# A change to a kernel

A Trainium2 kernel in raw Bass. Each change is traced through the code before it is run; then its result is given, and at the end why.

## The inputs

The reference program's inputs, by name, type and shape:

~~~text
x: float32 [32, 56, 256]
ctx_2048: float32 [32, 1500, 256]
g_xattn: float32 [1]
g_ffn: float32 [1]
L0_xattn_Wq: float32 [256, 256]
L0_xattn_Wk: float32 [256, 256]
L0_xattn_Wv: float32 [256, 256]
L0_ffn_W_gate: float32 [16, 256]
L0_ffn_W_qkv: float32 [768, 256]
~~~

## The kernel

This version passes the check below. Parts that the changes do not touch are left out, as marked.

~~~python
from contextlib import ExitStack
import concourse.bass as bass
from concourse import mybir
F32 = mybir.dt.float32
F32R = mybir.dt.float32r
F16 = mybir.dt.float16
BF16 = mybir.dt.bfloat16
ALU = mybir.AluOpType
ACT = mybir.ActivationFunctionType
AX = mybir.AxisListType
P = 128
B, N, D = 32, 56, 256
M = 1500
H, DH = 32, 8
FH, FD = 16, 16
TILES = 12
MT = M // TILES
PAIRS = B // 2
HALF = 64
IC = D // P
G = 8
TRI = (H + 2) // 3
VW = DH + 1
PAIR_TILES = 2 * TILES
AHEAD_P, AHEAD_T = 3, 5
VB = 6
LN_EPS, RMS_EPS = 1e-5, 1e-6
MASKED = -3.0e38
def gated_attention_kernel(nc, x, ctx_in, g_xattn, g_ffn, wq, wk, wv, w_gate, w_qkv, out):
    with ExitStack() as stack:
        def sb(name, shape, dt=F32):
            return stack.enter_context(nc.sbuf_tensor(name, shape, dt))
        def psum(name, shape):
            return stack.enter_context(nc.psum_tensor(name, shape, F32))
        def sem(name):
            return stack.enter_context(nc.semaphore(name))
        S = psum("S", [P, 4, 512])
        PV = psum("PV", [P, 512])
        Y = psum("Y", [P, 512])
        XC = psum("XC", [P, 512])
        XK = psum("XK", [P, 512])
        x_ctx = XC[:, 0:256].rearrange("p (c m) -> p c m", c=IC)
        x_key = XK[:, 0:256].bitcast(F16).rearrange("p (c m) -> p c m", c=4)
        ident = sb("ident", [P, P])
        ident16 = sb("ident16", [P, P], F16)
# ... lines 46 to 50 left out
        gates = sb("gates", [P, 2])
        tg = sb("tg", [P, 2])
        wn_kv = sb("wn_kv", [P, 2, 2, D])
        wn_q = sb("wn_q", [P, 2, D])
        wn_qkv = sb("wn_qkv", [P, 6, D])
        wn_g = sb("wn_g", [FH, D])
        w_hi = sb("w_hi", [P, IC, 2, H, DH], F32R)
        w_lo = sb("w_lo", [P, IC, 2, H, DH], F32R)
        wq_t = sb("wq_t", [P, IC, D])
        wqkv_t = sb("wqkv_t", [P, IC, 3 * D])
        wg_t = sb("wg_t", [P, IC, FH])
        xs = sb("xs", [P, PAIRS, D])
        q_t = sb("q_t", [P, G, PAIRS + 1, P], F16)
        CH = 4
# ... lines 65 to 69 left out
        nt = sb("nt", [P, CH * H])
        xn = sb("xn", [P, CH, D])
        xn_t = sb("xn_t", [P, CH, IC, P])
        q_sb = sb("q_sb", [P, CH * H, DH])
        q_sq = sb("q_sq", [P, CH * H, DH])
        q_ms = sb("q_ms", [P, CH * H])
        q_ln = sb("q_ln", [P, CH * H])
        q_r = sb("q_r", [P, CH * H])
        q4 = sb("q4", [P, CH, G, 4, 32], F16)
        cx = sb("cx", [P, 2, TILES, D])
        cth = sb("cth", [P, 2, IC, P], F32R)
        ctl = sb("ctl", [P, 2, IC, P], F32R)
        v9 = sb("v9", [P, VB, 33 * VW + 8])
# ... lines 83 to 98 left out
        kt = sb("kt", [P, G, P], F16)
        q_bd = sb("q_bd", [P, 2, G, 4, N], F16)
        prob = sb("prob", [P, 2, H * N])
        pvs = sb("pvs", [P, 504])
        got = sb("got", [P, H * VW])
        rden = sb("rden", [P, H])
        att = sb("att", [P, H, DH])
# ... lines 106 to 123 left out
        vs_bd = sb("vs_bd", [P, 2, 2, 2, FD + 1])
        smax = sb("smax", [P, FH])
        sdif = sb("sdif", [P, FH, N])
        pr = sb("pr", [P, FH, HALF])
        pt = sb("pt", [P, 8, P])
        ry = sb("ry", [P, FH])
        yo = sb("yo", [P, FH, FD])
        s_mem, s_id, s_const, s_ld, s_wt, s_wc, s_tanh = map(sem, (
            "s_mem", "s_id", "s_const", "s_ld", "s_wt", "s_wc", "s_tanh"))
        s_vz = sem("s_vz")
        s_dc = sem("s_dc")
        ln_stat, ln_agg, ln_ve, ln_ln, ln_r0, ln_x = map(sem, (
            "ln_stat", "ln_agg", "ln_ve", "ln_ln", "ln_r0", "ln_x"))
        nw = sem("nw")
        q_tr, q_te, q_mm, q_cp, q_sqd, q_msd, q_lnd, q_r0, q_hat, q_hi, q_lo, q_t4, q_done = map(sem, (
            "q_tr", "q_te", "q_mm", "q_cp", "q_sqd", "q_msd", "q_lnd", "q_r0", "q_hat", "q_hi", "q_lo", "q_t4",
            "q_done"))
        ctx_loaded = [sem("ctx_loaded0"), sem("ctx_loaded1")]
        t1_done, cth_ready, ctl_ready, proj_done, sq_done, ms_done, me_done, kln_done, r0_done = map(sem, (
            "t1_done", "cth_ready", "ctl_ready", "proj_done", "sq_done", "ms_done", "me_done", "kln_done",
# ... lines 144 to 147 left out
        sca_done, scb_done, expa_done, expb_done, qbd_ready = map(sem, (
            "sca_done", "scb_done", "expa_done", "expb_done", "qbd_ready"))
# ... lines 150 to 158 left out
        def ffn_steps(eng, step):
            for u in range(-4, 2):
                step(u, u)
            with eng.Fori(0, (PAIRS - 6) // 2) as i:
                U = eng.snap(i * 2)
                for u in (2, 3):
                    step(u, U + u)
            for u in range(PAIRS - 4, PAIRS):
                step(u, u)
        def is_tile(t):
            return 0 <= t < PAIRS
        def ffn_store(sp):
            with sp.Fori(0, PAIRS) as t:
                sp.wait_ge(f_out, t + 1)
                for j in range(2):
                    sp.dma_start(out[bass.ds(t * 2 + j, 1)].rearrange("o n d -> (o n) d"),
                                 xs[HALF * j:HALF * j + N, bass.ds(t, 1)].rearrange("p o d -> p (o d)")
                                 ).then_inc(f_stored, 16)
            sp.wait_ge(f_stored, 16 * B)
        def ffn_gpsimd(pool):
            def build_k(T):
                pool.wait_ge(f_kst, T + 1)
                nc.gpsimd.tensor_tensor(
                    ks_bd[:], ks_t[:].rearrange("p (j o k) -> p j o k", j=2, o=1)[:, :, :, 0:N]
                    .broadcast_to((P, 2, 8, N)),
                    mask8[:].rearrange("p (j h o) -> p j h o", j=1, o=1).broadcast_to((P, 2, 8, N)), ALU.mult
                ).then_inc(f_ksb, 1)
            with pool.Fori(0, PAIRS) as t:
                build_k(t)
        def norm_estimate(act, which):
            act.wait_ge(ln_ve, which + 1)
            nc.scalar.activation(vln[:, which], ve[:, which], ACT.Ln).then_inc(ln_ln, 1)
            act.wait_ge(ln_ln, which + 1)
            nc.scalar.activation(rst[:, which], vln[:, which], ACT.Exp, scale=-0.5).then_inc(ln_r0, 1)
        def newton_step(dve, y, arg, tmp, base):
            nc.vector.tensor_tensor(tmp, y, y, ALU.mult).then_inc(nw, 1)
            dve.wait_ge(nw, base + 1)
            nc.vector.scalar_tensor_tensor(tmp, tmp, -0.5, arg, ALU.mult, ALU.mult).then_inc(nw, 1)
            dve.wait_ge(nw, base + 2)
            nc.vector.scalar_tensor_tensor(y, tmp, 1.5, y, ALU.add, ALU.mult).then_inc(nw, 1)
            dve.wait_ge(nw, base + 3)
        def layer_norm(dve, which, nw_base):
            for t in range(PAIRS):
                dve.wait_ge(ln_stat, which * PAIRS + t + 1)
                nc.vector.bn_aggr(mv[:, which, t], stats[:, which, t]).then_inc(ln_agg, 1)
            dve.wait_ge(ln_agg, (which + 1) * PAIRS)
            nc.vector.tensor_scalar(ve[:, which], mv[:, which, :, 1], LN_EPS, None, ALU.add).then_inc(ln_ve, 1)
            dve.wait_ge(ln_r0, which + 1)
            newton_step(dve, rst[:, which], ve[:, which], nt[:, 0:PAIRS], nw_base)
        def normed(dst, which, t):
            tile = bass.ds(t, 1)
            return nc.vector.tensor_scalar(
                dst, xs[:, tile].rearrange("p o d -> p (o d)"), mv[:, which, tile, 0], rst[:, which, tile],
                ALU.subtract, ALU.mult)
        def ffn_scalar(act):
            norm_estimate(act, 1)
            def gate_exp(T):
                act.wait_ge(f_gdif, T + 1)
                nc.scalar.activation(gexp[:], gdif[:], ACT.Exp, accum_out=gsum[:]).then_inc(f_gexp, 1)
            def x_out(T):
                act.wait_ge(f_t1, T + 1)
                nc.scalar.copy(xt2[:], x_ctx).then_inc(f_xt, 1)
            def probs_out(T):
                act.wait_ge(f_t3, T + 1)
                nc.scalar.copy(pt[:].rearrange("p (a h) q -> p a (h q)", a=2), S[:, 2:4]).then_inc(f_pt, 1)
            def values(t, T):
                act.wait_ge(f_vs, T + 1)
                for j in range(2):
                    for h in range(2):
                        tail = nc.scalar.copy(vs_bd[HALF * h:HALF * h + HALF, t % 2, j, h, 0:FD],
                                              vsh[HALF * j:HALF * j + HALF, t % 2])
                tail.then_inc(f_vsb, 1)
            def k_out(t, T):
                act.wait_ge(f_t2, T + 1)
                if t > 0:
                    act.wait_ge(f_ksb, T)
                nc.scalar.copy(ks_t[:], XC[:, 256:384]).then_inc(f_kst, 1)
            def score_exp(T):
                act.wait_ge(f_sdif, T + 1)
                nc.scalar.activation(pr[:, :, 0:N], sdif[:], ACT.Exp, scale=FD ** -0.5).then_inc(f_exp, 1)
            def q_out(t, T):
                act.wait_ge(f_q, T + 1)
                nc.scalar.copy(qt2[:, t % 2], XK[:, 0:256].rearrange("p (c m) -> p c m", c=2)).then_inc(f_qt, 1)
            def step(u, U):
                if is_tile(u + 3):
                    x_out(U + 3)
                if is_tile(u):
                    probs_out(U)
                if is_tile(u + 2):
                    k_out(u + 2, U + 2)
                if is_tile(u + 1):
                    values(u + 1, U + 1)
                    score_exp(U + 1)
                if is_tile(u + 3):
                    q_out(u + 3, U + 3)
                    gate_exp(U + 3)
            ffn_steps(act, step)
        def ffn_vector(dve):
            layer_norm(dve, 1, 3 + 3 * CH)
            def row(T):
                return xs[:, bass.ds(T, 1)].rearrange("p o d -> p (o d)")
# ... lines 260 to 289 left out
            def centre(t, T):
                scores = S[:, 0:2, 0:8 * N].rearrange("p c (h k) -> p c h k", h=8)
                dve.wait_ge(f_att, T + 1)
                nc.vector.tensor_reduce(smax[:].rearrange("p (c h) -> p c h", c=2), scores, AX.X, ALU.max
                                        ).then_inc(f_smax, 1)
                dve.wait_ge(f_smax, T + 1)
                if t > 0:
                    dve.wait_ge(f_exp, T)
                nc.vector.tensor_tensor(sdif[:].rearrange("p (c h) k -> p c h k", c=2), scores,
                                        smax[:].rearrange("p (c h o) -> p c h o", c=2, o=1)
                                        .broadcast_to((P, 2, 8, N)), ALU.subtract).then_inc(f_sdif, 1)
            def finish(T):
                got = PV[:, 0:FH * (FD + 1)].rearrange("p (h c) -> p h c", c=FD + 1)
                dve.wait_ge(f_y, T + 1)
                nc.vector.reciprocal(ry[:], got[:, :, FD]).then_inc(f_ry, 1)
                dve.wait_ge(f_ry, T * 2 + 1)
                nc.vector.tensor_tensor(yo[:], got[:, :, 0:FD], ry[:].rearrange("p (h o) -> p h o", o=1)
                                        .broadcast_to((P, FH, FD)), ALU.mult).then_inc(f_ry, 1)
                dve.wait_ge(f_ry, T * 2 + 2)
                nc.vector.tensor_tensor(row(T), row(T), yo[:].rearrange("p h d -> p (h d)"), ALU.add
                                        ).then_inc(f_out, 1)
            def step(u, U):
                if is_tile(u + 1):
                    centre(u + 1, U + 1)
                if is_tile(u + 4):
                    if u + 4 > 0:
                        dve.wait_ge(f_t1, U + 4)
                    normed(xn2[:], 1, U + 4).then_inc(f_xn, 1)
                if is_tile(u + 3):
                    gate(u + 3, U + 3)
                if is_tile(u):
                    finish(U)
# ... lines 322 to 325 left out
            def x_transpose(T):
                pe.wait_ge(f_xn, T + 1)
                for c in range(IC):
                    tail = nc.tensor.transpose(x_ctx[:, c], xn2[:, c * P:c * P + P], ident[:])
                tail.then_inc(f_t1, 1)
# ... lines 331 to 346 left out
            def k_transpose(t, T):
                pe.wait_ge(f_rep, T + 1)
                if t + 1 < PAIRS:
                    pe.wait_ge(f_xt, T + 2)
                nc.tensor.transpose(XC[:, 256:384], ks_rep[:].rearrange("p h d -> p (h d)"), ident[:]
                                    ).then_inc(f_t2, 1)
# ... lines 353 to 368 left out
            def prob_transpose(t, T):
                pe.wait_ge(f_exp, T + 1)
                for h in range(8):
                    tail = nc.tensor.transpose(S[:, 2 + h // 4, (h % 4) * P:(h % 4 + 1) * P],
                                               pr[:, 2 * h:2 * h + 2].rearrange("p a k -> p (a k)"), ident[:])
                tail.then_inc(f_t3, 1)
            def weigh2(t, T):
                pe.wait_ge(f_pt, T + 1)
                pe.wait_ge(f_vsb, T + 1)
                if t > 0:
                    pe.wait_ge(f_out, T)
                for h in range(8):
                    for j in range(2):
                        tail = nc.tensor.matmul(
                            PV[HALF * j:HALF * j + HALF, h * 2 * (FD + 1):(h + 1) * 2 * (FD + 1)],
                            pt[:, h, HALF * j:HALF * j + HALF], vs_bd[:, t % 2, j].rearrange("p h d -> p (h d)"),
                            start=True, stop=True)
                tail.then_inc(f_y, 1)
# ... lines 387 to 398 left out
                    weigh2(u, U)
            ffn_steps(pe, step)
        block = stack.enter_context(nc.Block())
        N_LOADS = 9
        @block.sync
        def _(sp):
            sp.wait_ge(s_mem, 1)
            for j in range(2):
                sp.dma_start(xs[HALF * j:HALF * j + N], x.rearrange("(p j) n d -> j n p d", j=2)[j]).then_inc(s_ld, 16)
            sp.dma_start(wn_q[:], wq.rearrange("(r p) i -> p r i", p=P)).then_inc(s_ld, 16)
            sp.dma_start(wn_kv[:, 0], wk.rearrange("(r p) i -> p r i", p=P)).then_inc(s_ld, 16)
            sp.dma_start(wn_kv[:, 1], wv.rearrange("(r p) i -> p r i", p=P)).then_inc(s_ld, 16)
            sp.dma_start(wn_qkv[:], w_qkv.rearrange("(r p) i -> p r i", p=P)).then_inc(s_ld, 16)
            sp.dma_start(wn_g[:], w_gate).then_inc(s_ld, 16)
            sp.dma_start(gates[:, 0:1], g_xattn.rearrange("(o a) -> o a", o=1).broadcast_to((P, 1))).then_inc(s_ld, 16)
            sp.dma_start(gates[:, 1:2], g_ffn.rearrange("(o a) -> o a", o=1).broadcast_to((P, 1))).then_inc(s_ld, 16)
            rows = ctx_in.rearrange("b (p t) d -> b p t d", t=TILES)
            for b in range(2):
                sp.dma_start(cx[0:MT, b], rows[b]).then_inc(ctx_loaded[b], 16)
            with sp.Fori(0, PAIRS - 1) as pair:
                for b in range(2):
                    sp.wait_ge(t1_done, pair * PAIR_TILES + TILES * (b + 1))
                    sp.dma_start(cx[0:MT, b], rows[bass.ds(pair * 2 + (2 + b), 1)].rearrange("o p t d -> (o p) t d")
                                 ).then_inc(ctx_loaded[b], 16)
            sp.wait_ge(t1_done, B * TILES - TILES)
            sp.dma_start(cx[0:MT, 0], rows[0]).then_inc(ctx_loaded[0], 16)
            ffn_store(sp)
        @block.gpsimd
        def _(pool):
            nc.gpsimd.memset(c_eps[:], RMS_EPS)
            nc.gpsimd.memset(c_half[:], -0.5)
            nc.gpsimd.memset(c_three[:], 1.5)
            nc.gpsimd.memset(ident[:], 0.0).then_inc(s_id, 1)
            pool.wait_ge(s_id, 1)
            nc.gpsimd.affine_select(out=ident[:], in_=ident[:], compare_op=ALU.not_equal, fill=1.0, base=0,
                                    pattern=[[-1, P]], channel_multiplier=1).then_inc(s_id, 1)
            nc.gpsimd.memset(causal[:], 0.0).then_inc(s_id, 1)
            pool.wait_ge(s_id, 3)
            nc.gpsimd.affine_select(out=causal[:], in_=causal[:], compare_op=ALU.is_ge, fill=MASKED, base=0,
                                    pattern=[[1, HALF]], channel_multiplier=-1).then_inc(s_id, 1)
            def build_q(par, pair):
                src = q_t[:, :, bass.ds(pair, 1), HALF * par:HALF * par + N]
                nc.gpsimd.tensor_tensor(
                    q_bd[:, par], src.rearrange("p g o n -> p g o n").broadcast_to((P, G, 4, N)),
                    mask_q[:].rearrange("p (o h) n -> p o h n", o=1).broadcast_to((P, G, 4, N)),
                    ALU.mult).then_inc(qbd_ready, 1)
            def keys_rsqrt(T, k):
                pool.wait_ge(ms_done, T + 1)
                nc.gpsimd.tensor_tensor(kme[:, k % 2], kms[:, k % 2], c_eps[:], ALU.add).then_inc(me_done, 1)
                pool.wait_ge(me_done, T + 1)
                pool.wait_ge(r0_done, T + 1)
                nc.gpsimd.tensor_tensor(kmh[:], kme[:, k % 2], c_half[:], ALU.mult)
                nc.gpsimd.tensor_tensor(kn1[:], kr0[:, k % 2], kr0[:, k % 2], ALU.mult).then_inc(newton, 1)
                pool.wait_ge(newton, T * 4 + 1)
                nc.gpsimd.tensor_tensor(kn2[:], kn1[:], kmh[:], ALU.mult).then_inc(newton, 1)
                pool.wait_ge(newton, T * 4 + 2)
                nc.gpsimd.tensor_tensor(kn3[:], kn2[:], c_three[:], ALU.add).then_inc(newton, 1)
                pool.wait_ge(newton, T * 4 + 3)
                nc.gpsimd.tensor_tensor(kr[:, k % 2], kn3[:], kr0[:, k % 2], ALU.mult).then_inc(newton, 1)
            pool.wait_ge(s_const, 1)
            pool.wait_ge(q_done, CH)
            build_q(0, 0)
            for k in range(AHEAD_P + 1):
                keys_rsqrt(k, k)
            with pool.Fori(0, PAIRS) as pair:
                T0 = pool.snap(pair * PAIR_TILES)
                for k in range(1, PAIR_TILES + 1):
                    keys_rsqrt(T0 + (k + AHEAD_P), k + AHEAD_P)
                    if k % TILES == 2:
                        par = k // TILES
                        build_q(1 - par, pair + par)
            ffn_gpsimd(pool)
        @block.scalar
        def _(act):
            act.wait_ge(s_ld, 16 * N_LOADS)
            nc.scalar.activation(tg[:], gates[:], ACT.Tanh).then_inc(s_tanh, 1)
            nc.scalar.preload_act_table_set("natural_log_exp_and_others")
            act.wait_ge(s_wt, 1)
            nc.scalar.copy(wq_t[:].rearrange("p c (r o) -> p c r o", r=2),
                           S[:, 2].rearrange("p (c r o) -> p c r o", c=IC, r=2)).then_inc(s_wc, 1)
            for n, bank in enumerate((S[:, 3], Y, XK)):
                nc.scalar.copy(wqkv_t[:, :, n * 256:n * 256 + 256].rearrange("p c (r o) -> p c r o", r=2),
                               bank[:].rearrange("p (c r o) -> p c r o", c=IC, r=2)).then_inc(s_wc, 1)
            nc.scalar.copy(wg_t[:], XC[:, 0:IC * FH].rearrange("p (c o) -> p c o", c=IC)).then_inc(s_wc, 1)
            norm_estimate(act, 0)
            with act.Fori(0, CH) as c:
                act.wait_ge(q_tr, c + 1)
                nc.scalar.copy(xn_t[:].rearrange("p (a u) c m -> p a (u c m)", a=2), S[:, 0:2]).then_inc(q_te, 1)
                act.wait_ge(q_mm, c + 1)
                nc.scalar.activation(q_sq[:].rearrange("p (a h) d -> p a (h d)", a=2), S[:, 2:4], ACT.Square,
                                     scale=DH ** -0.5).then_inc(q_sqd, 1)
                nc.scalar.copy(q_sb[:].rearrange("p (a h) d -> p a (h d)", a=2), S[:, 2:4]).then_inc(q_cp, 1)
                act.wait_ge(q_msd, c + 1)
                nc.scalar.activation(q_ln[:], q_ms[:], ACT.Ln).then_inc(q_lnd, 1)
                act.wait_ge(q_lnd, c + 1)
                nc.scalar.activation(q_r[:], q_ln[:], ACT.Exp, scale=-0.5).then_inc(q_r0, 1)
            def drain_projection(T, k):
                act.wait_ge(proj_done, T + 1)
                nc.scalar.copy(v9[:, k % VB, 0:H * VW].rearrange("p (h c) -> p h c", c=VW)[:, :, 0:DH],
                               Y[:, 256:512].rearrange("p (h d) -> p h d", d=DH))
                y_keys = Y[:, 0:256].rearrange("p (h d) -> p h d", d=DH)
                nc.scalar.activation(ksq[:, k % 2], y_keys, ACT.Square, scale=DH ** -0.5).then_inc(sq_done, 1)
                if k >= 2:
                    act.wait_ge(khat_done, T - 1)
                nc.scalar.copy(kc[:, k % 2], y_keys).then_inc(y_free, 1)
            def context_hi(T, k):
                act.wait_ge(t1_done, T + 1)
                nc.scalar.copy(cth[:, k % 2], x_ctx).then_inc(cth_ready, 1)
            def keys_estimate(T, k):
                act.wait_ge(me_done, T + 1)
                nc.scalar.activation(kln[:, k % 2], kme[:, k % 2], ACT.Ln).then_inc(kln_done, 1)
                act.wait_ge(kln_done, T + 1)
                nc.scalar.activation(kr0[:, k % 2], kln[:, k % 2], ACT.Exp, scale=-0.5).then_inc(r0_done, 1)
            def exps(T, k, half, scores, done):
                act.wait_ge(scores, T + 1)
                dst = prob[0:MT, k % 2, half * 896:half * 896 + 896].rearrange("p (a n) -> p a n", a=2)
                nc.scalar.activation(dst, S[0:MT, 2 * half:2 * half + 2, 0:448], ACT.Exp,
                                     scale=DH ** -0.5).then_inc(done, 1)
            act.wait_ge(q_cp, CH)
            nc.scalar.copy(kln[:, 0], q_ln[:, 0:H]).then_inc(expa_done, 1)
            nc.scalar.copy(kln[:, 1], q_ln[:, 0:H]).then_inc(expb_done, 1)
            context_hi(0, 0)
            for k in range(AHEAD_P):
# ... lines 522 to 525 left out
            def act_step(T, k, pair):
                drain_projection(T + 3, k + 3)
                if k and k % TILES == 0:
                    act.wait_ge(pv_done, pair * 2 + k // TILES)
                    nc.scalar.copy(pvs[:], PV[:, 0:504]).then_inc(pvs_ready, 1)
                exps(T, k, 0, sca_done, expa_done)
                context_hi(T + 5, k + 5)
                exps(T, k, 1, scb_done, expb_done)
                keys_estimate(T + 3, k + 3)
                if k and k % TILES == 0:
                    rows = slice(HALF * (k // TILES - 1), HALF * (k // TILES - 1) + N)
                    act.wait_ge(sel_done, pair * 2 + k // TILES)
                    nc.scalar.copy(got[rows], PV[rows, 0:H * VW]).then_inc(pv_free, 1)
            act_step(0, 0, 0)
            with act.Fori(0, PAIRS) as pair:
# ... lines 541 to 543 left out
            ffn_scalar(act)
        @block.vector
        def _(dve):
            nc.vector.memset(xs[:], 0.0)
            nc.vector.memset(cx[96:P], 0.0).then_inc(s_mem, 1)
            nc.vector.memset(v9[:], 1.0)
            nc.vector.memset(q_t[:, :, PAIRS], 0.0)
            nc.vector.memset(pr[:], 0.0)
            nc.vector.memset(vs_bd[:], 0.0).then_inc(s_vz, 1)
            dve.wait_ge(s_vz, 1)
            for h in range(2):
                nc.vector.memset(vs_bd[HALF * h:HALF * h + HALF, :, :, h, FD], 1.0)
            for h in range(FH):
                nc.vector.memset(first[:, h:h + 1], float(FH - h))
            dve.wait_ge(s_id, 4)
            nc.vector.tensor_copy(ident16[:], ident[:])
            nc.vector.tensor_reduce(mask4[:], ident[:].rearrange("p (q h d) -> p h q d", q=4, h=4), AX.XY,
                                    ALU.add).then_inc(s_dc, 1)
            nc.vector.tensor_reduce(mask8[:], ident[:].rearrange("p (h d) -> p h d", h=8), AX.X, ALU.add)
            nc.vector.tensor_copy(spread[:], ident[0:HALF, 0:N].rearrange("p (o k) -> p o k", o=1)
                                  .broadcast_to((HALF, 8, N)))
            dve.wait_ge(s_dc, 1)
            nc.vector.tensor_copy(mask_q[:], mask4[:].rearrange("p (h o) -> p h o", o=1).broadcast_to((P, 4, N))
                                  ).then_inc(s_const, 1)
            dve.wait_ge(s_wt, 1)
            for w in range(2):
                for c in range(IC):
                    for r in range(2):
# ... lines 572 to 575 left out
            for w in range(2):
                for c in range(IC):
                    for r in range(2):
                        src = S[:, w].rearrange("p (c r h d e) -> p c r e h d", c=IC, r=2, h=8, d=DH)[:, c, r]
                        at = w * 16 + r * 8
                        nc.vector.tensor_tensor(w_lo[:, c, :, at:at + 8], src,
                                                w_hi[:, c, :, at:at + 8].bitcast(F32), ALU.subtract
                                                ).then_inc(s_wc, 1)
            dve.wait_ge(s_ld, 16 * N_LOADS)
            for t in range(PAIRS):
                nc.vector.bn_stats(stats[:, 0, t], xs[:, t]).then_inc(ln_stat, 1)
            layer_norm(dve, 0, 0)
            with dve.Fori(0, CH) as c:
                for u in range(CH):
                    normed(xn[:, u], 0, c * CH + u).then_inc(ln_x, 1)
                dve.wait_ge(q_sqd, c + 1)
                nc.vector.tensor_reduce(q_ms[:], q_sq[:], AX.X, ALU.add).then_inc(q_hat, 1)
                dve.wait_ge(q_hat, c * 3 + 1)
                nc.vector.tensor_scalar(q_ms[:], q_ms[:], RMS_EPS, None, ALU.add).then_inc(q_msd, 1)
                dve.wait_ge(q_r0, c + 1)
                newton_step(dve, q_r[:], q_ms[:], nt[:], c * 3 + 3)
                dve.wait_ge(q_cp, c + 1)
                nc.vector.tensor_tensor(q_sb[:], q_sb[:], q_r[:].rearrange("p (h o) -> p h o", o=1)
                                        .broadcast_to((P, CH * H, DH)), ALU.mult).then_inc(q_hat, 1)
                dve.wait_ge(q_hat, c * 3 + 2)
                hat = q_sb[:].rearrange("p (g o h) d -> p g o (h d)", o=1, h=4).broadcast_to((P, CH * G, 2, 32))
                q4v = q4[:].rearrange("p u g a r -> p (u g) a r")
                nc.vector.tensor_copy(q4v[:, :, 0:2], hat).then_inc(q_hat, 1)
                dve.wait_ge(q_hat, c * 3 + 3)
                nc.vector.tensor_tensor(q4v[:, :, 2:4], hat, q4v[:, :, 0:2], ALU.subtract).then_inc(q_lo, 1)
                dve.wait_ge(q_t4, c + 1)
                for u, bank in enumerate((XC, Y, XK, PV)):
                    tail = nc.vector.tensor_copy(q_t[:, :, bass.ds(c * CH + u, 1)].rearrange("p g o m -> p g (o m)"),
                                                 bank[:].bitcast(F16).rearrange("p (g m) -> p g m", g=G))
                tail.then_inc(q_done, 1)
            def context_lo(T, k):
                dve.wait_ge(cth_ready, T + 1)
                nc.vector.tensor_tensor(ctl[:, k % 2], x_ctx, cth[:, k % 2].bitcast(F32), ALU.subtract
                                        ).then_inc(ctl_ready, 1)
            def keys_ms(T, k):
                dve.wait_ge(sq_done, T + 1)
                nc.vector.tensor_reduce(kms[:, k % 2], ksq[:, k % 2], AX.X, ALU.add).then_inc(ms_done, 1)
            def keys_norm(T, k):
                dve.wait_ge(newton, T * 4 + 4)
                nc.vector.tensor_tensor(khat[:], kc[:, k % 2],
                                        kr[:, k % 2].rearrange("p (h o) -> p h o", o=1).broadcast_to((P, H, DH)),
                                        ALU.mult).then_inc(khat_done, 1)
            hat = khat[:].rearrange("p (g h) d -> p g (h d)", h=4)
            def keys_hi(T, k):
                dve.wait_ge(khat_done, T + 1)
                nc.vector.tensor_copy(kp[:, k % 2, :, 0], hat).then_inc(hi_done, 1)
            def keys_lo(T, k):
                dve.wait_ge(hi_done, T + 1)
                nc.vector.tensor_tensor(kp[:, k % 2, :, 1], hat, kp[:, k % 2, :, 0], ALU.subtract
                                        ).then_inc(lo_done, 1)
            def keys_spread(T, k):
                dve.wait_ge(t2_done, T + 1)
                for odd in range(2):
                    for dst in range(2):
                        tail = nc.vector.tensor_copy(
                            kt[HALF * dst:HALF * dst + HALF].rearrange("p (c o) m -> p c o m", o=2)[:, :, odd],
                            x_key[HALF * odd:HALF * odd + HALF])
                tail.then_inc(kt_ready, 1)
# ... lines 639 to 657 left out
            def dve_step(T, k, pair):
                keys_ms(T + 3, k + 3)
                keys_spread(T + 1, k + 1)
                keys_norm(T + 2, k + 2)
                context_lo(T + 5, k + 5)
                keys_hi(T + 2, k + 2)
                keys_lo(T + 2, k + 2)
                if k and k % TILES == 0:
                    normalise(k // TILES - 1, pair)
# ... lines 667 to 685 left out
        @block.tensor
        def _(pe):
            pe.wait_ge(s_id, 4)
            pe.wait_ge(s_ld, 16 * N_LOADS)
            for w in range(2):
                for c in range(IC):
                    for r in range(2):
                        nc.tensor.transpose(S[:, w, (c * 2 + r) * P:(c * 2 + r + 1) * P],
                                            wn_kv[:, w, r, c * P:c * P + P], ident[:])
            for c in range(IC):
                for r in range(2):
                    nc.tensor.transpose(S[:, 2, (c * 2 + r) * P:(c * 2 + r + 1) * P], wn_q[:, r, c * P:c * P + P],
# ... lines 698 to 703 left out
            for c in range(IC):
                tail = nc.tensor.transpose(XC[:, c * FH:c * FH + FH], wn_g[:, c * P:c * P + P], ident[0:FH, 0:FH])
            tail.then_inc(s_wt, 1)
            pe.wait_ge(s_wc, 13)
            with pe.Fori(0, CH) as c:
                pe.wait_ge(ln_x, c * CH + CH)
                for u in range(CH):
                    for k in range(IC):
                        tail = nc.tensor.transpose(S[:, u // 2, ((u % 2) * IC + k) * P:((u % 2) * IC + k + 1) * P],
                                                   xn[:, u, k * P:k * P + P], ident[:])
                tail.then_inc(q_tr, 1)
                pe.wait_ge(q_te, c + 1)
                for u in range(CH):
                    for k in range(IC):
                        tail = nc.tensor.matmul(S[:, 2 + u // 2, (u % 2) * D:(u % 2) * D + D], xn_t[:, u, k],
                                                wq_t[:, k], start=(k == 0), stop=(k == IC - 1))
                tail.then_inc(q_mm, 1)
                pe.wait_ge(q_lo, c + 1)
                for u, bank in enumerate((XC, Y, XK, PV)):
                    for g in range(G):
                        tail = nc.tensor.transpose(bank[:].bitcast(F16)[:, g * P:g * P + P],
                                                   q4[:, u, g].rearrange("p a r -> p (a r)"), ident16[:])
                tail.then_inc(q_t4, 1)
                pe.wait_ge(q_done, c + 1)
            def context_transpose(T, k):
                tile = k % TILES
                for c in range(IC):
                    tail = nc.tensor.transpose(x_ctx[:, c], cx[:, (k // TILES) % 2, tile, c * P:c * P + P], ident[:])
                tail.then_inc(t1_done, 1)
            def project(k):
                steps = [(a, w, c) for a, w in ((cth, w_hi), (cth, w_lo), (ctl, w_hi)) for c in range(IC)]
                for n, (a, w, c) in enumerate(steps):
                    tail = nc.tensor.matmul(Y[:], a[:, k % 2, c], w[:, c].rearrange("p e h d -> p (e h d)"),
                                            start=(n == 0), stop=(n == len(steps) - 1))
                tail.then_inc(proj_done, 1)
            def key_transpose(T, k):
                for c in range(4):
                    tail = nc.tensor.transpose(x_key[:, c], kp[:, k % 2, 2 * c:2 * c + 2].rearrange(
                        "p g a r -> p (g a r)"), ident16[:])
                tail.then_inc(t2_done, 1)
            def score(par, half, done):
                for g in range(4 * half, 4 * half + 4):
                    tail = nc.tensor.matmul(S[:, g // 2, (g % 2) * 4 * N:(g % 2 + 1) * 4 * N], kt[:, g],
                                            q_bd[:, par, g].rearrange("p h n -> p (h n)"), start=True, stop=True)
                tail.then_inc(done, 1)
# ... lines 749 to 760 left out
            def select(par):
                for slot in range(3):
                    for a in range(3):
                        dst = PV[HALF * par:HALF * par + N, 0:36 * VW].rearrange("p (s i a c) -> p s a i c", s=3, i=4,
                                                                                a=3)[:, slot, a]
                        tail = nc.tensor.matmul(
                            dst, pvs[:, slot * 3 * N + a * N:slot * 3 * N + a * N + N],
                            ident[:].rearrange("p (i r) -> p i r", r=32)[:, :, a * VW:a * VW + VW],
                            start=True, stop=True)
                tail.then_inc(sel_done, 1)
            pe.wait_ge(ctx_loaded[0], 16)
            context_transpose(0, 0)
            for k in range(AHEAD_P):
                pe.wait_ge(ctl_ready, k + 1)
# ... lines 775 to 816 left out
_INS = ["x", "ctx_2048", "g_xattn", "g_ffn", "L0_xattn_Wq", "L0_xattn_Wk", "L0_xattn_Wv", "L0_ffn_W_gate",
        "L0_ffn_W_qkv"]
def kernel(**inputs):
# ... lines 820 to 825 left out
    for name in _INS:
        a = _np.ascontiguousarray(inputs[name])
        arrays[f"in_{name}_dram"] = a
        args.append(nc.dram_tensor(f"in_{name}_dram", a.shape, _mybir.dt.from_np(a.dtype), kind="ExternalInput").ap())
    args.append(nc.dram_tensor("out_0_dram", (B, N, D), _mybir.dt.float32, kind="ExternalOutput").ap())
# ... lines 831 to 834 left out
~~~

## The check

Each version is built for the chip and then run in the instruction-level simulator with its race detector on. The run must end, and the outputs must be finite and agree with the reference within bounds. A version can fail by a data race, a semaphore race, a deadlock, NaN or inf, wrong values, a read of memory that it has not written, or a refusal by the build. The simulator fills memory that was never written with NaN and refuses most reads of bytes that still belong to an earlier tile. The race detector takes semaphore waits and drains, with what follows from them, as order. Queue order serves between TensorE's matmuls and transposes, except in the row-tile case below; on another engine it does not order a compute instruction's write after an earlier compute instruction's read, whatever the distance. It also counts as data races, when nothing orders them, two engines on one PSUM bank and 32-partition quadrant, reads included; two matmuls from different row tiles of one tiling mode into one bank and quadrant; and two Pool instructions in which different Q7 cores both read or both write the same 16 partitions, the cores being counted from each operand's start partition. A wait on an engine's compute instruction covers its earlier compute instructions. Most reads of SBUF or PSUM bytes last written under another tensor's name are refused, padding included.

## Change 1, to the kernel above

~~~diff
--- before.py
+++ after.py
@@ -70,12 +70,11 @@
         nt = sb("nt", [P, CH * H])
         xn = sb("xn", [P, CH, D])
         xn_t = sb("xn_t", [P, CH, IC, P])
-        q_sb = sb("q_sb", [P, CH * H, DH])
-        q_sq = sb("q_sq", [P, CH * H, DH])
+        q_sb = sb("q_sb", [P, 2, CH * H, DH])
         q_ms = sb("q_ms", [P, CH * H])
         q_ln = sb("q_ln", [P, CH * H])
         q_r = sb("q_r", [P, CH * H])
-        q4 = sb("q4", [P, CH, G, 4, 32], F16)
+        q4 = sb("q4", [P, CH * G, 4, 32], F16)
         cx = sb("cx", [P, 2, TILES, D])
         cth = sb("cth", [P, 2, IC, P], F32R)
         ctl = sb("ctl", [P, 2, IC, P], F32R)
@@ -99,6 +98,7 @@
         kt = sb("kt", [P, G, P], F16)
         q_bd = sb("q_bd", [P, 2, G, 4, N], F16)
         prob = sb("prob", [P, 2, H * N])
+        q_sq = prob[:, 0, 0:CH * H * DH].rearrange("p (h d) -> p h d", d=DH)
         pvs = sb("pvs", [P, 504])
         got = sb("got", [P, H * VW])
         rden = sb("rden", [P, H])
@@ -128,16 +128,16 @@
         pt = sb("pt", [P, 8, P])
         ry = sb("ry", [P, FH])
         yo = sb("yo", [P, FH, FD])
-        s_mem, s_id, s_const, s_ld, s_wt, s_wc, s_tanh = map(sem, (
-            "s_mem", "s_id", "s_const", "s_ld", "s_wt", "s_wc", "s_tanh"))
-        s_vz = sem("s_vz")
+        ld_kv, ld_w, ld_gates, ld_x, ld_pad = map(sem, ("ld_kv", "ld_w", "ld_gates", "ld_x", "ld_pad"))
+        s_fill, s_id, s_const, s_wkv, s_wt, s_wc, s_tanh = map(sem, (
+            "s_fill", "s_id", "s_const", "s_wkv", "s_wt", "s_wc", "s_tanh"))
         s_dc = sem("s_dc")
         ln_stat, ln_agg, ln_ve, ln_ln, ln_r0, ln_x = map(sem, (
             "ln_stat", "ln_agg", "ln_ve", "ln_ln", "ln_r0", "ln_x"))
         nw = sem("nw")
-        q_tr, q_te, q_mm, q_cp, q_sqd, q_msd, q_lnd, q_r0, q_hat, q_hi, q_lo, q_t4, q_done = map(sem, (
-            "q_tr", "q_te", "q_mm", "q_cp", "q_sqd", "q_msd", "q_lnd", "q_r0", "q_hat", "q_hi", "q_lo", "q_t4",
-            "q_done"))
+        q_tr, q_te, q_mm, q_cp, q_sqd, q_msd, q_lnd, q_r0, q_red, q_hat, q_hi, q_lo1, q_lo, q_t4, q_done = map(sem, (
+            "q_tr", "q_te", "q_mm", "q_cp", "q_sqd", "q_msd", "q_lnd", "q_r0", "q_red", "q_hat", "q_hi", "q_lo1", "q_lo",
+            "q_t4", "q_done"))
         ctx_loaded = [sem("ctx_loaded0"), sem("ctx_loaded1")]
         t1_done, cth_ready, ctl_ready, proj_done, sq_done, ms_done, me_done, kln_done, r0_done = map(sem, (
             "t1_done", "cth_ready", "ctl_ready", "proj_done", "sq_done", "ms_done", "me_done", "kln_done",
@@ -399,21 +399,24 @@
                     weigh2(u, U)
             ffn_steps(pe, step)
         block = stack.enter_context(nc.Block())
-        N_LOADS = 9
         @block.sync
         def _(sp):
-            sp.wait_ge(s_mem, 1)
+            sp.dma_start(wn_kv[:, 0], wk.rearrange("(r p) i -> p r i", p=P)).then_inc(ld_kv, 16)
+            sp.dma_start(wn_kv[:, 1], wv.rearrange("(r p) i -> p r i", p=P)).then_inc(ld_kv, 16)
+            sp.dma_start(wn_q[:], wq.rearrange("(r p) i -> p r i", p=P)).then_inc(ld_w, 16)
+            sp.dma_start(wn_qkv[:], w_qkv.rearrange("(r p) i -> p r i", p=P)).then_inc(ld_w, 16)
+            sp.dma_start(wn_g[:], w_gate).then_inc(ld_w, 16)
+            sp.dma_start(gates[:, 0:1], g_xattn.rearrange("(o a) -> o a", o=1).broadcast_to((P, 1))
+                         ).then_inc(ld_gates, 16)
+            sp.dma_start(gates[:, 1:2], g_ffn.rearrange("(o a) -> o a", o=1).broadcast_to((P, 1))
+                         ).then_inc(ld_gates, 16)
             for j in range(2):
-                sp.dma_start(xs[HALF * j:HALF * j + N], x.rearrange("(p j) n d -> j n p d", j=2)[j]).then_inc(s_ld, 16)
-            sp.dma_start(wn_q[:], wq.rearrange("(r p) i -> p r i", p=P)).then_inc(s_ld, 16)
-            sp.dma_start(wn_kv[:, 0], wk.rearrange("(r p) i -> p r i", p=P)).then_inc(s_ld, 16)
-            sp.dma_start(wn_kv[:, 1], wv.rearrange("(r p) i -> p r i", p=P)).then_inc(s_ld, 16)
-            sp.dma_start(wn_qkv[:], w_qkv.rearrange("(r p) i -> p r i", p=P)).then_inc(s_ld, 16)
-            sp.dma_start(wn_g[:], w_gate).then_inc(s_ld, 16)
-            sp.dma_start(gates[:, 0:1], g_xattn.rearrange("(o a) -> o a", o=1).broadcast_to((P, 1))).then_inc(s_ld, 16)
-            sp.dma_start(gates[:, 1:2], g_ffn.rearrange("(o a) -> o a", o=1).broadcast_to((P, 1))).then_inc(s_ld, 16)
+                batch = x.rearrange("(p j) n d -> j n p d", j=2)[j]
+                sp.dma_start(xs[HALF * j:HALF * j + N], batch).then_inc(ld_x, 16)
+                sp.dma_start(xs[HALF * j + N:HALF * j + HALF], batch[0:HALF - N]).then_inc(ld_x, 16)
             rows = ctx_in.rearrange("b (p t) d -> b p t d", t=TILES)
             for b in range(2):
+                sp.dma_start(cx[MT:P, b], rows[b, 0:P - MT]).then_inc(ld_pad, 16)
                 sp.dma_start(cx[0:MT, b], rows[b]).then_inc(ctx_loaded[b], 16)
             with sp.Fori(0, PAIRS - 1) as pair:
                 for b in range(2):
@@ -436,6 +439,14 @@
             pool.wait_ge(s_id, 3)
             nc.gpsimd.affine_select(out=causal[:], in_=causal[:], compare_op=ALU.is_ge, fill=MASKED, base=0,
                                     pattern=[[1, HALF]], channel_multiplier=-1).then_inc(s_id, 1)
+            nc.gpsimd.memset(v9[:], 1.0)
+            nc.gpsimd.memset(q_t[:, :, PAIRS], 0.0)
+            nc.gpsimd.memset(pr[:], 0.0)
+            nc.gpsimd.memset(vs_bd[:], 0.0).then_inc(s_fill, 1)
+            pool.wait_ge(s_fill, 1)
+            for h in range(2):
+                tail = nc.gpsimd.memset(vs_bd[HALF * h:HALF * h + HALF, :, :, h, FD], 1.0)
+            tail.then_inc(s_fill, 1)
             def build_q(par, pair):
                 src = q_t[:, :, bass.ds(pair, 1), HALF * par:HALF * par + N]
                 nc.gpsimd.tensor_tensor(
@@ -470,7 +481,7 @@
             ffn_gpsimd(pool)
         @block.scalar
         def _(act):
-            act.wait_ge(s_ld, 16 * N_LOADS)
+            act.wait_ge(ld_gates, 32)
             nc.scalar.activation(tg[:], gates[:], ACT.Tanh).then_inc(s_tanh, 1)
             nc.scalar.preload_act_table_set("natural_log_exp_and_others")
             act.wait_ge(s_wt, 1)
@@ -481,17 +492,29 @@
                                bank[:].rearrange("p (c r o) -> p c r o", c=IC, r=2)).then_inc(s_wc, 1)
             nc.scalar.copy(wg_t[:], XC[:, 0:IC * FH].rearrange("p (c o) -> p c o", c=IC)).then_inc(s_wc, 1)
             norm_estimate(act, 0)
-            with act.Fori(0, CH) as c:
-                act.wait_ge(q_tr, c + 1)
-                nc.scalar.copy(xn_t[:].rearrange("p (a u) c m -> p a (u c m)", a=2), S[:, 0:2]).then_inc(q_te, 1)
-                act.wait_ge(q_mm, c + 1)
-                nc.scalar.activation(q_sq[:].rearrange("p (a h) d -> p a (h d)", a=2), S[:, 2:4], ACT.Square,
-                                     scale=DH ** -0.5).then_inc(q_sqd, 1)
-                nc.scalar.copy(q_sb[:].rearrange("p (a h) d -> p a (h d)", a=2), S[:, 2:4]).then_inc(q_cp, 1)
-                act.wait_ge(q_msd, c + 1)
-                nc.scalar.activation(q_ln[:], q_ms[:], ACT.Ln).then_inc(q_lnd, 1)
-                act.wait_ge(q_lnd, c + 1)
-                nc.scalar.activation(q_r[:], q_ln[:], ACT.Exp, scale=-0.5).then_inc(q_r0, 1)
+            for c in range(CH + 1):
+                if c < CH:
+                    act.wait_ge(q_tr, c + 1)
+                    nc.scalar.copy(xn_t[:].rearrange("p (a u) c m -> p a (u c m)", a=2), S[:, 0:2]).then_inc(q_te, 1)
+                if c > 0:
+                    act.wait_ge(q_msd, c)
+                    nc.scalar.activation(q_ln[:], q_ms[:], ACT.Ln).then_inc(q_lnd, 1)
+                    act.wait_ge(q_lnd, c)
+                    nc.scalar.activation(q_r[:], q_ln[:], ACT.Exp, scale=-0.5).then_inc(q_r0, 1)
+                if c < CH:
+                    act.wait_ge(q_mm, c + 1)
+                    if c > 0:
+                        act.wait_ge(q_red, c)
+                    nc.scalar.activation(q_sq.rearrange("p (a h) d -> p a (h d)", a=2), S[:, 2:4], ACT.Square,
+                                         scale=DH ** -0.5).then_inc(q_sqd, 1)
+                    nc.scalar.copy(q_sb[:, c % 2].rearrange("p (a h) d -> p a (h d)", a=2), S[:, 2:4]
+                                   ).then_inc(q_cp, 1)
+                if c > 0:
+                    act.wait_ge(q_t4, c)
+                    for u, bank in enumerate((XC, Y, XK, PV)):
+                        tail = nc.scalar.copy(q_t[:, :, (c - 1) * CH + u],
+                                              bank[:].bitcast(F16).rearrange("p (g m) -> p g m", g=G))
+                    tail.then_inc(q_done, 1)
             def drain_projection(T, k):
                 act.wait_ge(proj_done, T + 1)
                 nc.scalar.copy(v9[:, k % VB, 0:H * VW].rearrange("p (h c) -> p h c", c=VW)[:, :, 0:DH],
@@ -514,7 +537,7 @@
                 dst = prob[0:MT, k % 2, half * 896:half * 896 + 896].rearrange("p (a n) -> p a n", a=2)
                 nc.scalar.activation(dst, S[0:MT, 2 * half:2 * half + 2, 0:448], ACT.Exp,
                                      scale=DH ** -0.5).then_inc(done, 1)
-            act.wait_ge(q_cp, CH)
+            act.wait_ge(s_fill, 2)
             nc.scalar.copy(kln[:, 0], q_ln[:, 0:H]).then_inc(expa_done, 1)
             nc.scalar.copy(kln[:, 1], q_ln[:, 0:H]).then_inc(expb_done, 1)
             context_hi(0, 0)
@@ -544,15 +567,6 @@
             ffn_scalar(act)
         @block.vector
         def _(dve):
-            nc.vector.memset(xs[:], 0.0)
-            nc.vector.memset(cx[96:P], 0.0).then_inc(s_mem, 1)
-            nc.vector.memset(v9[:], 1.0)
-            nc.vector.memset(q_t[:, :, PAIRS], 0.0)
-            nc.vector.memset(pr[:], 0.0)
-            nc.vector.memset(vs_bd[:], 0.0).then_inc(s_vz, 1)
-            dve.wait_ge(s_vz, 1)
-            for h in range(2):
-                nc.vector.memset(vs_bd[HALF * h:HALF * h + HALF, :, :, h, FD], 1.0)
             for h in range(FH):
                 nc.vector.memset(first[:, h:h + 1], float(FH - h))
             dve.wait_ge(s_id, 4)
@@ -565,7 +579,7 @@
             dve.wait_ge(s_dc, 1)
             nc.vector.tensor_copy(mask_q[:], mask4[:].rearrange("p (h o) -> p h o", o=1).broadcast_to((P, 4, N))
                                   ).then_inc(s_const, 1)
-            dve.wait_ge(s_wt, 1)
+            dve.wait_ge(s_wkv, 1)
             for w in range(2):
                 for c in range(IC):
                     for r in range(2):
@@ -581,33 +595,37 @@
                         nc.vector.tensor_tensor(w_lo[:, c, :, at:at + 8], src,
                                                 w_hi[:, c, :, at:at + 8].bitcast(F32), ALU.subtract
                                                 ).then_inc(s_wc, 1)
-            dve.wait_ge(s_ld, 16 * N_LOADS)
+            dve.wait_ge(ld_x, 64)
             for t in range(PAIRS):
                 nc.vector.bn_stats(stats[:, 0, t], xs[:, t]).then_inc(ln_stat, 1)
             layer_norm(dve, 0, 0)
-            with dve.Fori(0, CH) as c:
-                for u in range(CH):
-                    normed(xn[:, u], 0, c * CH + u).then_inc(ln_x, 1)
-                dve.wait_ge(q_sqd, c + 1)
-                nc.vector.tensor_reduce(q_ms[:], q_sq[:], AX.X, ALU.add).then_inc(q_hat, 1)
-                dve.wait_ge(q_hat, c * 3 + 1)
-                nc.vector.tensor_scalar(q_ms[:], q_ms[:], RMS_EPS, None, ALU.add).then_inc(q_msd, 1)
-                dve.wait_ge(q_r0, c + 1)
-                newton_step(dve, q_r[:], q_ms[:], nt[:], c * 3 + 3)
-                dve.wait_ge(q_cp, c + 1)
-                nc.vector.tensor_tensor(q_sb[:], q_sb[:], q_r[:].rearrange("p (h o) -> p h o", o=1)
-                                        .broadcast_to((P, CH * H, DH)), ALU.mult).then_inc(q_hat, 1)
-                dve.wait_ge(q_hat, c * 3 + 2)
-                hat = q_sb[:].rearrange("p (g o h) d -> p g o (h d)", o=1, h=4).broadcast_to((P, CH * G, 2, 32))
-                q4v = q4[:].rearrange("p u g a r -> p (u g) a r")
-                nc.vector.tensor_copy(q4v[:, :, 0:2], hat).then_inc(q_hat, 1)
-                dve.wait_ge(q_hat, c * 3 + 3)
-                nc.vector.tensor_tensor(q4v[:, :, 2:4], hat, q4v[:, :, 0:2], ALU.subtract).then_inc(q_lo, 1)
-                dve.wait_ge(q_t4, c + 1)
-                for u, bank in enumerate((XC, Y, XK, PV)):
-                    tail = nc.vector.tensor_copy(q_t[:, :, bass.ds(c * CH + u, 1)].rearrange("p g o m -> p g (o m)"),
-                                                 bank[:].bitcast(F16).rearrange("p (g m) -> p g m", g=G))
-                tail.then_inc(q_done, 1)
+            for c in range(CH + 1):
+                if c < CH:
+                    if c > 0:
+                        dve.wait_ge(q_tr, c)
+                    for u in range(CH):
+                        tail = normed(xn[:, u], 0, c * CH + u)
+                    tail.then_inc(ln_x, 1)
+                if c > 0:
+                    dve.wait_ge(q_sqd, c)
+                    nc.vector.tensor_reduce(q_ms[:], q_sq, AX.X, ALU.add).then_inc(q_red, 1)
+                    dve.wait_ge(q_red, c)
+                    nc.vector.tensor_scalar(q_ms[:], q_ms[:], RMS_EPS, None, ALU.add).then_inc(q_msd, 1)
+                    dve.wait_ge(q_r0, c)
+                    newton_step(dve, q_r[:], q_ms[:], nt[:], c * 3)
+                    dve.wait_ge(q_cp, c)
+                    q = q_sb[:, (c - 1) % 2]
+                    nc.vector.tensor_tensor(q, q, q_r[:].rearrange("p (h o) -> p h o", o=1)
+                                            .broadcast_to((P, CH * H, DH)), ALU.mult).then_inc(q_hat, 1)
+                    dve.wait_ge(q_hat, c)
+                    if c > 1:
+                        dve.wait_ge(q_t4, c - 1)
+                    hat = q.rearrange("p (g o h) d -> p g o (h d)", o=1, h=4)
+                    nc.vector.tensor_copy(q4[:, :, 0:2], hat.broadcast_to((P, CH * G, 2, 32))).then_inc(q_hi, 1)
+                    dve.wait_ge(q_hi, c)
+                    nc.vector.tensor_tensor(q4[:, :, 2:3], hat, q4[:, :, 0:1], ALU.subtract).then_inc(q_lo1, 1)
+                    dve.wait_ge(q_lo1, c)
+                    nc.vector.tensor_copy(q4[:, :, 3], q4[:, :, 2]).then_inc(q_lo, 1)
             def context_lo(T, k):
                 dve.wait_ge(cth_ready, T + 1)
                 nc.vector.tensor_tensor(ctl[:, k % 2], x_ctx, cth[:, k % 2].bitcast(F32), ALU.subtract
@@ -686,12 +704,14 @@
         @block.tensor
         def _(pe):
             pe.wait_ge(s_id, 4)
-            pe.wait_ge(s_ld, 16 * N_LOADS)
+            pe.wait_ge(ld_kv, 32)
             for w in range(2):
                 for c in range(IC):
                     for r in range(2):
-                        nc.tensor.transpose(S[:, w, (c * 2 + r) * P:(c * 2 + r + 1) * P],
-                                            wn_kv[:, w, r, c * P:c * P + P], ident[:])
+                        tail = nc.tensor.transpose(S[:, w, (c * 2 + r) * P:(c * 2 + r + 1) * P],
+                                                   wn_kv[:, w, r, c * P:c * P + P], ident[:])
+            tail.then_inc(s_wkv, 1)
+            pe.wait_ge(ld_w, 48)
             for c in range(IC):
                 for r in range(2):
                     nc.tensor.transpose(S[:, 2, (c * 2 + r) * P:(c * 2 + r + 1) * P], wn_q[:, r, c * P:c * P + P],
@@ -705,26 +725,33 @@
                 tail = nc.tensor.transpose(XC[:, c * FH:c * FH + FH], wn_g[:, c * P:c * P + P], ident[0:FH, 0:FH])
             tail.then_inc(s_wt, 1)
             pe.wait_ge(s_wc, 13)
-            with pe.Fori(0, CH) as c:
-                pe.wait_ge(ln_x, c * CH + CH)
-                for u in range(CH):
-                    for k in range(IC):
-                        tail = nc.tensor.transpose(S[:, u // 2, ((u % 2) * IC + k) * P:((u % 2) * IC + k + 1) * P],
-                                                   xn[:, u, k * P:k * P + P], ident[:])
-                tail.then_inc(q_tr, 1)
-                pe.wait_ge(q_te, c + 1)
-                for u in range(CH):
-                    for k in range(IC):
-                        tail = nc.tensor.matmul(S[:, 2 + u // 2, (u % 2) * D:(u % 2) * D + D], xn_t[:, u, k],
-                                                wq_t[:, k], start=(k == 0), stop=(k == IC - 1))
-                tail.then_inc(q_mm, 1)
-                pe.wait_ge(q_lo, c + 1)
-                for u, bank in enumerate((XC, Y, XK, PV)):
-                    for g in range(G):
-                        tail = nc.tensor.transpose(bank[:].bitcast(F16)[:, g * P:g * P + P],
-                                                   q4[:, u, g].rearrange("p a r -> p (a r)"), ident16[:])
-                tail.then_inc(q_t4, 1)
-                pe.wait_ge(q_done, c + 1)
+            for c in range(CH + 1):
+                if c < CH:
+                    pe.wait_ge(ln_x, c + 1)
+                    for u in range(CH):
+                        for k in range(IC):
+                            tail = nc.tensor.transpose(
+                                S[:, u // 2, ((u % 2) * IC + k) * P:((u % 2) * IC + k + 1) * P],
+                                xn[:, u, k * P:k * P + P], ident[:])
+                    tail.then_inc(q_tr, 1)
+                    pe.wait_ge(q_te, c + 1)
+                    if c > 0:
+                        pe.wait_ge(q_cp, c)
+                    for u in range(CH):
+                        for k in range(IC):
+                            tail = nc.tensor.matmul(S[:, 2 + u // 2, (u % 2) * D:(u % 2) * D + D], xn_t[:, u, k],
+                                                    wq_t[:, k], start=(k == 0), stop=(k == IC - 1))
+                    tail.then_inc(q_mm, 1)
+                if c > 0:
+                    pe.wait_ge(q_lo, c)
+                    if c > 1:
+                        pe.wait_ge(q_done, c - 1)
+                    for u, bank in enumerate((XC, Y, XK, PV)):
+                        for g in range(G):
+                            tail = nc.tensor.transpose(bank[:].bitcast(F16)[:, g * P:g * P + P],
+                                                       q4[:, u * G + g].rearrange("p a r -> p (a r)"), ident16[:])
+                    tail.then_inc(q_t4, 1)
+            pe.wait_ge(q_done, CH)
             def context_transpose(T, k):
                 tile = k % TILES
                 for c in range(IC):
@@ -768,6 +795,7 @@
                             ident[:].rearrange("p (i r) -> p i r", r=32)[:, :, a * VW:a * VW + VW],
                             start=True, stop=True)
                 tail.then_inc(sel_done, 1)
+            pe.wait_ge(ld_pad, 32)
             pe.wait_ge(ctx_loaded[0], 16)
             context_transpose(0, 0)
             for k in range(AHEAD_P):
~~~

### Trace

1. The diff, hunk by hunk.
- `q_sb` becomes [P,2,128,8]; `q_sq` is dropped as a tensor; `q4` becomes [P,32,4,32].
- `q_sq` is now the view `prob[:, 0, 0:1024]`.
- Semaphores `ld_*`, `s_fill`, `s_wkv`, `q_red`, `q_lo1` are added; `s_mem`, `s_ld`, `s_vz` go.
- SP: loads are split over `ld_*`; DMAs fill pad rows `xs[56:64]`, `xs[120:128]`, `cx[125:128]`.
- Pool: takes the memsets of `v9`, `q_t[:, :, 16]`, `pr`, `vs_bd`.
- ACT: tanh waits on `ld_gates`; the q loop is skewed over c=0..4 and evacuates XC, Y, XK, PV into `q_t`; the `q_cp` wait becomes `s_fill >= 2`.
- DVE: memsets removed; waits on `s_wkv` and `ld_x`; skewed q loop.
- PE: waits on `ld_kv`, `ld_w`; increments `s_wkv`; skewed q loop; waits on `ld_pad`.

2. Load counts. `ld_kv` 2×16=32, `ld_w` 3×16=48, `ld_gates` 32, `ld_x` 4×16=64, `ld_pad` 32. Every wait asks for the full total, so no partial set of increments can meet it. `s_wc >= 13` is 5 ACT plus 8 DVE increments, also a total.

3. Pad rows. `batch[0:8]` is [8,16,256], matching `xs[56:64]`; `rows[b, 0:3]` is [3,12,256], matching `cx[125:128, b]`. The four `xs` DMAs cover partitions 0-55, 56-63, 64-119, 120-127 without overlap, and with the DVE memset gone no earlier writer needs `s_mem`. Do nonzero pad rows reach the output? `build_k` takes keys `0:N`, `pr[:, :, N:64]` stays zero against finite values, `exps` uses `0:MT`, and the store takes N rows per half. `weigh`, `normalise`, `gate` and `score2` are partly left out. On the printed lines the pad data stays out of the result.

4. Early `s_wkv`. DVE reads `S[:, 0]` and `S[:, 1]` while PE writes `S[:, 2]` and XC; ACT reads `S[:, 2]`, `S[:, 3]`, Y, XK, XC after `s_wt`. The banks differ. Lines 698-703 and 572-575 are left out.

5. Progress of the skewed loop.
- c=0: DVE gives `ln_x`=1; PE `q_tr`=1; ACT `q_te`=1; PE `q_mm`=1; ACT `q_sqd`=`q_cp`=1.
- c=1: DVE (`q_tr>=1`) gives `ln_x`=2, `q_red`=`q_msd`=1; PE `q_tr`=2; ACT `q_te`=2, `q_r0`=1; PE (`q_cp>=1`) `q_mm`=2; DVE `q_lo`=1; PE `q_t4`=1; ACT `q_done`=1.
- c=2: PE also needs `q_done>=1`, DVE `q_t4>=1`; both come from trip 1.
- c=4: only the `c > 0` parts run; `q_done` reaches 4, meeting the PE and Pool waits.
- `newton_step` bases are 3, 6, 9, 12, ending at `nw`=15, equal to `3 + 3 * CH` in `ffn_vector`.
No cycle forms.

6. Buffer reuse in the loop.
- `xn`: rewritten after `dve.wait_ge(q_tr, c)`.
- `S[:, 0:2]`: PE met `q_te >= c` in the trip before.
- `xn_t`: `q_tr >= c+1` covers PE's matmuls of trip c-1.
- `S[:, 2:4]`: `pe.wait_ge(q_cp, c)` covers both the Square and the copy.
- `q_sq`: `act.wait_ge(q_red, c)` precedes the Square.
- `q_sb[:, 0]` at c=2: last read in DVE trip 1; `q_msd >= 2` comes from DVE trip 2 and covers it.
- `q_ln`, `q_r`, `q_ms`: the chain Exp → `q_r0` → DVE → `q_msd` → Ln orders each rewrite.
- `q4`: `dve.wait_ge(q_t4, c - 1)`, which itself follows `q_lo`.
- XC, Y, XK, PV: first trip behind `s_wc >= 13`, later `q_done >= c-1`, finally `pe.wait_ge(q_done, CH)`.
Each has its closing wait.

7. Shapes and values. `hat` is [P,32,1,32]; slots 0 and 1 get the f16 high part, slot 2 gets `hat - q4[:, :, 0:1]` after `q_hi`, slot 3 copies slot 2 after `q_lo1`. That equals the old `2:4` subtraction. `q4[:, u*G+g]` is the old `q4[:, u, g]`. ACT reads PSUM as F16 [P,8,128] and writes SBUF; the Trainium skill, "PSUM — Partial Sum Buffer", lets ScalarE read any dtype at element alignment. Indices `(c-1)*4+u` run 0..15.

8. The `prob` alias and the removed `q_cp` wait. 1024 ≤ 1792 columns, same tensor name. The first `exps` writes `prob[0:125, 0, 0:896]`; the last read of `q_sq` is DVE's reduce at c=4, covered by `act.wait_ge(q_msd, 4)`. The `kln` copies read `q_ln` after `q_lnd >= 4`. Nothing was resting on the removed wait.

9. Consumers of the Pool memsets. All operands are SBUF. `act.wait_ge(s_fill, 2)` precedes ACT's writes to `v9`, `pr`, `vs_bd`; PE reads them only behind later ACT increments. `build_q` reads `q_t[:, :, 16]` at pair 15, par 1, after `pool.wait_ge(s_fill, 1)`. ACT's `q_t` writes touch slots 0..15, other bytes than slot 16. The two `s_fill` increments are separated by Pool's own wait.

10. Neighbours of the new memsets on Pool. Counting cores from the operand's start partition, as the check does:
- `memset(vs_bd[:], 0.0)`: cores 4-7 write partitions 64-127.
- h=0, `vs_bd[0:64, ...]`: cores 0-3 write partitions 0-63.
- h=1, `vs_bd[64:128, :, :, 1, FD]`: start 64, so cores 0-3 write partitions 64-127.
The full memset against h=1 is ordered by `pool.wait_ge(s_fill, 1)`; h=0 and h=1 share no partitions. The next Pool instruction is `build_q(0, 0)`, writing `q_bd[:, 0]` from partition 0: cores 4-7 write partitions 64-127. Different cores thus write the same 16-partition groups in consecutive instructions.

11. Does anything order h=1 before `build_q(0, 0)`? Pool waits on `s_const >= 1` and `q_done >= 4` only. `s_const` comes from DVE, behind `s_id >= 4`, an increment earlier than the new memsets. `q_done`=4 comes from ACT's c=4 copies, issued before `act.wait_ge(s_fill, 2)`; no printed PE or DVE line waits on `s_fill`. Pool never waits for `s_fill >= 2`. The Trainium skill, "GPSIMD Engine Reference", says consecutive Pool instructions are no barrier between Q7 cores. The first later cover is `me_done` inside `keys_rsqrt(0, 0)`, after `build_q`. The two accesses are to different tensors, but the check words this rule by partitions, not bytes, and includes read against read, so disjoint bytes do not close it. The pair is unordered on every schedule.

12. Weighing. Counts, shapes, bank use and the skewed pipeline all close. One fault stands: the h=1 memset at start partition 64 and `build_q(0, 0)`, two Pool writes to partitions 64-127 from different cores with no wait between them. It is met before the main attention loop. The doubt is whether the detector also demands overlapping bytes; in that case the version would pass. The forecast is a data race.

Verdict before the run: it fails with a data race (chance of passing: 33 in 100).

### Result

The version failed with a data race.

~~~text
RaceCondition: Serialization hazard (Pool instruction with Q7 core 0 writing SBUF partitions 64-79 then Pool instruction with Q7 core 4 writing SBUF partitions 64-79): the earlier instruction is Pool instruction #18 and engine Pool is only synchronized with Pool instructions through #16 when the current instruction issues; two Q7 cores both reading, or both writing, the same 16 SBUF partitions at the same time can corrupt data and hang the Pool engine (seen on trn2 hardware). Make the Pool engine wait for the earlier instruction's completion before it issues the current one.
Earlier instruction:
I-158 :  PL Memset out=[dt.float32@vs_bd_set+8737:[[136, 64], [34, 4]]] mode=Const constant=1065353216  update:S[s_fill]++1
Current instruction:
I-161 :  PL TensorTensor wait:S[q_done]>=4 out=[dt.float16@q_bd_set:[[3584, 128], [1, 1792]]] in=[dt.float16@q_t_set:[[17408, 128], [2176, 8], [0, 4], [1, 56]], dt.float16@mask_q_set:[[224, 128], [0, 8], [1, 224]]] op=AluOpType.mult  update:S[qbd_ready]++1
~~~

## Trying a fix

Steps 10 and 11 found this fault. I-158 is the h=1 memset: offset 8737 is 64*136+33. Its core 0 writes partitions 64-79; in I-161, `build_q(0, 0)`, core 4 does. `s_fill >= 1` cannot cover I-158, so Pool must wait for `s_fill >= 2` before `build_q`.

~~~diff
--- before.py
+++ after.py
@@ -448,4 +448,5 @@
                 tail = nc.gpsimd.memset(vs_bd[HALF * h:HALF * h + HALF, :, :, h, FD], 1.0)
             tail.then_inc(s_fill, 1)
+            pool.wait_ge(s_fill, 2)
             def build_q(par, pair):
                 src = q_t[:, :, bass.ds(pair, 1), HALF * par:HALF * par + N]
~~~

Both `s_fill` increments come from Pool before the new wait, the second on the h=1 memset itself, so the wait can be met and covers both half memsets before any later Pool instruction. No other engine has to act for it, so no deadlock arises. The h=0 and h=1 memsets write disjoint partitions. The residual risk is a fault hidden behind this one, in the padding rows or the skewed query loop, whose printed waits all close. Chance of passing: 89 in 100.

The patched version passed the check.

The pass confirms that the patch closes the reported pair, though the patched version was not run on a chip. It is a true cure: Pool waits for the second `s_fill` increment, which the h=1 memset itself raises. It keeps the whole change and gives up only an overlap of the memsets with `build_q(0, 0)`.

## Why change 1 failed

The rule comes from the message: two Q7 cores writing the same 16 partitions need a wait, even in different tensors. Before the change the partition-64 memset ran on VectorE, and every printed Pool operand started at partition 0, so each core kept to its own partitions. The Trainium skill, "GPSIMD Engine Reference", agrees that consecutive Pool instructions are no barrier. This kernel was not run on a chip.

The trace in hindsight. Steps 10 and 11 decided it. The doubt in step 12 is settled: disjoint bytes in different tensors still count.

Step 11 has one false claim: "The first later cover is `me_done`". The earlier `pool.wait_ge(ms_done, T + 1)` likely already covers the memset, since `ms_done` follows `sq_done`, which ScalarE raises after `act.wait_ge(s_fill, 2)`; the calls that start this chain are partly left out. It too comes after `build_q(0, 0)`.

Steps 2 (the `s_wc` split of 5 plus 8), 3, 4 and 9 rested partly on left-out lines; the patched version keeps those parts and passes.

To carry over. When instructions are moved onto Pool, count the cores from each operand's start partition, and wherever different cores in two Pool instructions both read, or both write, the same 16 partitions, look for a Pool wait that follows the first one's completion before the second, whatever the tensor; an operand that does not start at partition 0, in either instruction, is the sign to look for. A wait by another engine on that semaphore helps only if Pool waits on something raised after it.
